# A change to a kernel

A Trainium2 kernel in raw Bass. Each change is traced through the code before it is run; then its result is given, and at the end why.

## The inputs

From the reference program:

~~~python
kernel_name = 'mk_prb_d1_jaxref_r8_f050e0'
~~~

The reference program's inputs, by name, type and shape:

~~~text
L0_attn_x: float32 [2, 1024, 128]
L0_attn_Wq: float32 [128, 128]
L0_attn_Wk: float32 [128, 128]
L0_attn_Wv: float32 [128, 128]
L0_attn_g_scale: float32 []
L0_ffn_g1: float32 [128]
L0_ffn_g2: float32 [128]
L0_ffn_wq: float32 [128, 128]
L0_ffn_wk: float32 [128, 32]
L0_ffn_wv: float32 [128, 32]
L0_ffn_wo: float32 [128, 128]
L0_ffn_gate: float32 [128, 4]
L0_ffn_w1: float32 [4, 128, 384]
L0_ffn_w2: float32 [4, 384, 128]
L0_ffn_w3: float32 [4, 128, 384]
~~~

## The kernel

This version passes the check below. Parts that the changes do not touch are left out, as marked.

~~~python
from contextlib import ExitStack
import concourse.bass as bass
from concourse import mybir
F32 = mybir.dt.float32
F32R = mybir.dt.float32r
ALU = mybir.AluOpType
ACT = mybir.ActivationFunctionType
AX = mybir.AxisListType
P = 128
BATCH, SEQ, DIM = 2, 1024, 128
TILES = BATCH * SEQ // P
SEQ_TILES = SEQ // P
CT = 4
CHUNKS = TILES // CT
CHUNK = CT * P
HEADS, KV_HEADS, HD = 16, 4, 8
GROUP = 4
GROUPS = HEADS // GROUP
ITERS = BATCH * GROUPS
EXPERTS, HIDDEN = 4, 384
HT = HIDDEN // P
QK_HEADS = 2 * HEADS
ROPE_HEADS = HEADS + KV_HEADS
GROUP_ROPE = GROUP + 1
QK_COLS, ROPE_COLS, V_COLS = 2 * DIM, ROPE_HEADS * HD, DIM + KV_HEADS * HD
# ... lines 26 to 28 left out
BIG = 3e38
BANK = 512
HALVES = 2
HALF_COLS = HALVES * HD
PRODUCT_ROWS = 4 * HD
MAX_ROWS = PRODUCT_ROWS + 1
SHIFT_ROW = PRODUCT_ROWS + 1
SCORE_ROWS = SHIFT_ROW + 2
HEAD_ROWS = 64
COS_GROUP_COLS = GROUP * HALF_COLS
# ... lines 39 to 101 stand in the diff
    with ctx:
        def sb(name, shape, dt=F32):
            return ctx.enter_context(nc.sbuf_tensor(name, shape, dt))
        def sem(name):
            return ctx.enter_context(nc.semaphore(name))
        def rounded(ap):
            return ap.bitcast(F32R)
# ... lines 109 to 117 left out
        ident = sb("ident", [P, P])
        mask_q = sb("mask_q", [P, BANK])
# ... lines 120 to 127 left out
        q_cos_t = [sb(f"q_cos_t{i}", [P, 2, SEQ]) for i in range(2)]
        k_cos_t = [sb(f"k_cos_t{i}", [P, 2, SEQ]) for i in range(2)]
# ... lines 130 to 146 stand in the diff
        w_2 = parts_rope[:, 0:EXPERTS * HIDDEN].rearrange("p (e d) -> p e d", d=DIM)
        room = probs[:, :, :, :].rearrange("p a h s -> p (a h s)")
# ... lines 149 to 153 left out
        unit = part(2048, CT * QK_COLS)
# ... lines 155 to 160 left out
        hidden = [part(2048 + 1536 * i, HT * CHUNK).rearrange("p (h n) -> p h n", h=HT) for i in range(2)]
# ... lines 162 to 169 left out
        neg_abs_g = sb("neg_abs_g", [P, 1])
        cos_shift = sb("cos_shift", [P, 2 * SEQ // P])
# ... lines 172 to 179 stand in the diff
        wqkv_landed = sem("wqkv_landed")
        small_landed = sem("small_landed")
# ... lines 182 to 185 left out
        buffers_cleared = sem("buffers_cleared")
        rows_cleared = sem("rows_cleared")
# ... lines 188 to 199 left out
        projections_read = sem("projections_read")
# ... lines 201 to 209 left out
        second_halves = sem("second_halves")
        scores_ready = sem("scores_ready")
# ... lines 212 to 225 stand in the diff
            "transposed", "copied", "projected", "residual", "squares", "squares_summed", "cos_added", "all_added")}
        gating_done = {n: sem("gating_" + n) for n in (
            "mean_squares", "rms", "rms_inverse", "normalised", "transposed", "copied", "products", "logits_copied",
            "logits_transposed", "weight_steps", "logit_exps")}
        experts_done = {n: sem("experts_" + n) for n in (
# ... lines 231 to 245 stand in the diff
                    for flat, width in ((parts_cos, width_cos), (parts_rope, width_rope))]
        def rope_columns(c):
            return w_qk[:, QK_COLS:].rearrange("p (g c) -> p g c", g=GROUPS)[:, :, c]
        @block.sync
        def _(sp):
            for c in range(CHUNKS):
                b, t0 = divmod(c * CT, SEQ_TILES)
                src = x[b, t0 * P:(t0 + CT) * P, :].rearrange("(t p) d -> p t d", p=P)
                dst = x_tok[:, c * CHUNK:(c + 1) * CHUNK].rearrange("p (t d) -> p t d", t=CT)
# ... lines 255 to 262 left out
            def copy_rows(signal, to, row, of, first, rows):
                sp.dma_start(to[row:row + rows, :], of[first:first + rows, :]).then_inc(signal, 16)
            def lay_out_queries(signal, to, of):
                for h in range(GROUP):
                    base, first = (h % 2) * HEAD_ROWS, h * HALF_COLS
                    copy_rows(signal, to[:, h // 2, :], base, of, first, HALF_COLS)
                    copy_rows(signal, to[:, h // 2, :], base + HALF_COLS, of, first, HALF_COLS)
            def lay_out_key(signal, to, base, of, first):
                copy_rows(signal, to, base, of, first, HALF_COLS)
# ... lines 272 to 292 stand in the diff
                    for s in range(2):
                        row = i * HEAD_ROWS + SHIFT_ROW + s
                        sp.dma_start(q_cos_t[buffer][row:row + 1, :, :], shift_parts[:, s, :])\
# ... lines 296 to 298 left out
            for it in range(ITERS):
                if it < ITERS - 1:
                    lay_out_rope(it + 1)
                if it == GROUPS:
# ... lines 303 to 314 stand in the diff
                b, t0 = divmod(c * CT, SEQ_TILES)
                dst = out[b, t0 * P:(t0 + CT) * P, :].rearrange("(t p) d -> p t d", p=P)
                sp.wait_ge(experts_done["outputs_summed"], (c + 1) * EXPERTS + 2)
                sp.dma_start(dst, x_tok[:, c * CHUNK:(c + 1) * CHUNK].rearrange("p (t d) -> p t d", t=CT))\
                  .then_inc(experts_done["stored"], 16)
            sp.wait_ge(experts_done["stored"], 16 * CHUNKS)
        @block.gpsimd
        def _(pool):
# ... lines 323 to 327 left out
            diagonal = mask_q[:, BANK - P:BANK]
            pool.affine_select(out=diagonal, in_=diagonal, compare_op=ALU.is_ge, fill=MASKED,
                               base=0, pattern=[[-1, P]], channel_multiplier=1).then_inc(constants_made, 1)
            pool.memset(v_cos_pad[:, :, :, HD:], 0.0).then_inc(buffers_cleared, 1)
# ... lines 332 to 354 stand in the diff
                if c:
                    pool.wait_ge(second_halves, 2 * c)
                table = slice((c % 2) * CT * HD, (c % 2 + 1) * CT * HD)
# ... lines 358 to 362 left out
                half = HD // 2
# ... lines 364 to 371 left out
            def pad_values(it):
# ... lines 373 to 375 left out
                width = KV_HEADS * HD
                for t in range(SEQ_TILES):
                    at = (b * SEQ_TILES + t) * width + g * HD
# ... lines 379 to 382 left out
                for t in range(SEQ_TILES):
                    at = (b * SEQ_TILES + t) * DIM + g * GROUP * HD
# ... lines 385 to 387 left out
            pool.wait_ge(v_copied, CHUNKS)
            pool.wait_ge(projections_read, CHUNKS)
            pool.wait_ge(buffers_cleared, 9)
# ... lines 391 to 405 stand in the diff
            pool.wait_ge(ffn_in_done["cos_added"], ITERS)
            for c in range(CHUNKS):
                chunk = slice(c * CHUNK, (c + 1) * CHUNK)
                pool.wait_ge(ffn_in_done["residual"], c + 1)
                pool.tensor_tensor(x_tok[:, chunk], x_tok[:, chunk], xn[:, chunk], ALU.add)\
                   .then_inc(ffn_in_done["all_added"], 1)
        @block.scalar
        def _(act):
# ... lines 414 to 432 left out
            def project_chunk(c):
                more = c < CHUNKS - 1
# ... lines 435 to 459 left out
            for c in range(CHUNKS):
                project_chunk(c)
# ... lines 462 to 473 stand in the diff
            def copy_attention(c):
                act.wait_ge(ffn_in_done["transposed"], c + 1)
                if c >= 2:
                    act.wait_ge(ffn_in_done["projected"], c - 1)
                act.activation(att_t[c % 2], ps[:, c % 2, :], ACT.Copy).then_inc(ffn_in_done["copied"], 1)
            def square(c):
                act.wait_ge(ffn_in_done["residual"], c + 1)
# ... lines 481 to 492 left out
            for c in range(CHUNKS):
                act.wait_ge(gating_done["transposed"], c + 1)
                act.activation(xf_t[:, c * CHUNK:(c + 1) * CHUNK], ps[:, 4 + c % 2, :], ACT.Copy,
                               scale=g2_col[:, :]).then_inc(gating_done["copied"], 1)
# ... lines 497 to 501 left out
            for c in range(CHUNKS):
                for k in range(EXPERTS * HT):
                    act.wait_ge(experts_done["up_products"], c * (EXPERTS * HT) + (k + 1))
                    act.wait_ge(experts_done["hidden"], c * (EXPERTS * HT) + (k + 1))
                    act.activation(gated[k % 2], ps[:, k % 2, :], ACT.Silu).then_inc(experts_done["silus"], 1)
        @block.vector
        def _(dve):
            step0 = [0]
            def link(ins):
# ... lines 511 to 517 stand in the diff
                dve.wait_ge(x_landed[t // CT], 16)
                ins = dve.bn_stats(stat[:, t, :], x_tok[:, t * DIM:(t + 1) * DIM])
            link(ins)
            dve.tensor_tensor(s_mean[:, :], stat[:, :, 1], stat[:, :, 4], ALU.add).then_inc(dve_steps_stats, 1)
            dve.tensor_tensor(s_diff[:, :], stat[:, :, 1], stat[:, :, 4], ALU.subtract).then_inc(dve_steps_stats, 1)
# ... lines 523 to 541 left out
            def project_chunk(c):
# ... lines 543 to 550 left out
                width = CT * KV_HEADS * HD
# ... lines 552 to 575 left out
                dve.tensor_tensor(rounded(cos_parts[:, :, 1, :]), unit_h, cos_parts[:, :, 0, :], ALU.subtract)\
                   .then_inc(second_halves, 1)
# ... lines 578 to 648 stand in the diff
            q_cols, k_cols = rope_columns(slice(0, GROUP * HD)), rope_columns(slice(GROUP * HD, GROUP_ROPE * HD))
            dve.tensor_scalar(q_cols, q_cols, g1_col[:, :], float(HD) ** -0.5, ALU.mult, ALU.mult)\
               .then_inc(weights_scaled, 1)
            dve.tensor_scalar(k_cols, k_cols, g1_col[:, :], None, ALU.mult).then_inc(weights_scaled, 1)
            dve.tensor_scalar(w_v[:, DIM:V_COLS], w_v[:, DIM:V_COLS], g1_col[:, :], None, ALU.mult)\
               .then_inc(weights_scaled, 1)
            dve.tensor_scalar(neg_abs_g[:, :], g_col[:, :], -1.0, None, ALU.mult).then_inc(cos_shift_steps, 1)
# ... lines 656 to 661 left out
            dve.tensor_copy(rounded(shift_parts[:, 0, :]), cos_shift[:, :]).then_inc(cos_shift_steps, 1)
# ... lines 663 to 666 left out
            dve.wait_ge(xt_in_psum, 1)
            stage_xn(1)
# ... lines 669 to 696 stand in the diff
                dve.tensor_tensor(xn[:, chunk], xn[:, chunk], ps[:, 2 + c % 2, :], ALU.add)\
                   .then_inc(ffn_in_done["residual"], 1)
            def sum_squares(c):
                dve.wait_ge(ffn_in_done["squares"], c + 1)
                dve.tensor_reduce(sum_sq[:, c * CT:(c + 1) * CT], f_stage[c % 2].rearrange("p (t d) -> p t d", t=CT),
                                  AX.X, ALU.add).then_inc(ffn_in_done["squares_summed"], 1)
# ... lines 703 to 765 left out
            def add_expert(c, e):
# ... lines 767 to 769 left out
                for t in range(CT):
                    acc_t = x_tok[:, c * CHUNK + t * DIM:c * CHUNK + (t + 1) * DIM]
                    at = (c * CT + t) * EXPERTS + e
# ... lines 773 to 791 left out
        def _(pe):
# ... lines 793 to 798 left out
            def project_chunk(c):
                pe.wait_ge(xt_ready, c + 1)
                pe.wait_ge(projections_read, c)
                for t in range(CT):
                    pe.matmul(ps[:, t, 0:QK_COLS + ROPE_COLS], xn_t[:, t * P:(t + 1) * P], w_qk[:, :],
                              start=True, stop=True)
                for t in range(CT):
# ... lines 806 to 824 stand in the diff
                        if kind == "cos":
                            at = tile * QK_HEADS * HALF_COLS + g * 2 * COS_GROUP_COLS
                            src = parts_cos[:, at:at + 2 * COS_GROUP_COLS]
                        else:
# ... lines 829 to 857 stand in the diff
                    i, a = h % 2, h // 2
                    rows = slice(i * HEAD_ROWS, i * HEAD_ROWS + SCORE_ROWS)
                    if kind == COS:
                        keys, queries = k_cos_t[it % 2][rows, a, :], q_cos_t[it % 2][rows, a, :]
                    else:
                        keys, queries = k_causal_t[it % 2][rows, :], q_causal_t[it % 2][rows, a, :]
                    at = a * width if len(heads) == GROUP else 0
                    ins = pe.matmul(slot(n)[:, i, at:at + width], rounded(keys[:, j * P:(j + 1) * P]),
# ... lines 866 to 886 stand in the diff
            pe.wait_ge(weights_scaled, 3)
            for c in range(CHUNKS):
# ... lines 889 to 922 stand in the diff
                for t in range(CT):
                    ins = pe.transpose(ps[:, c % 2, t * P:(t + 1) * P], att_causal[:, c * CT + t, :], ident[:, :])
                ins.then_inc(ffn_in_done["transposed"], 1)
            def project_out(c):
                pe.wait_ge(ffn_in_done["copied"], c + 1)
                if c >= 2:
                    pe.wait_ge(ffn_in_done["residual"], c - 1)
# ... lines 930 to 932 left out
                ins.then_inc(ffn_in_done["projected"], 1)
            pe.wait_ge(rest_landed, 32)
            pe.wait_ge(expert_weights_landed, 48)
            pe.wait_ge(probs_ready, ITERS * STEPS)
            transpose_attention(0)
# ... lines 938 to 944 stand in the diff
            project_out(3)
            def up(c, k):
                e, h = divmod(k, HT)
                tokens = xf_t[:, c * CHUNK:(c + 1) * CHUNK]
                pe.wait_ge(experts_done["hidden"], c * (EXPERTS * HT) + k + 1)
# ... lines 950 to 1019 left out
~~~

## The check

Each version is built for the chip and then run in the instruction-level simulator with its race detector on. The run must end, and the outputs must be finite and agree with the reference within bounds. A version can fail by a data race, a semaphore race, a deadlock, NaN or inf, wrong values, a read of memory that it has not written, or a refusal by the build. The simulator fills memory that was never written with NaN and refuses most reads of bytes that still belong to an earlier tile. The race detector takes semaphore waits and drains, with what follows from them, as order. Queue order serves between TensorE's matmuls and transposes, except in the row-tile case below; on another engine it does not order a compute instruction's write after an earlier compute instruction's read, whatever the distance. It also counts as data races, when nothing orders them, two engines on one PSUM bank and 32-partition quadrant, reads included; two matmuls from different row tiles of one tiling mode into one bank and quadrant; and two Pool instructions in which different Q7 cores both read or both write the same 16 partitions, the cores being counted from each operand's start partition. A wait on an engine's compute instruction covers its earlier compute instructions. Most reads of SBUF or PSUM bytes last written under another tensor's name are refused, padding included.

## Change 1, to the kernel above

~~~diff
--- before.py
+++ after.py
@@ -39,63 +39,87 @@
 ROPE_GROUP_COLS = GROUP_ROPE * HALF_COLS
 PAIRS = ((0, 1), (2, 3))
 ALL = (0, 1, 2, 3)
-COS_STEPS = [(j, pair, half * BANK, BANK) for j in range(SEQ_TILES) for half in range(2) for pair in PAIRS]
-CAUSAL_STEPS = []
-for _j in range(SEQ_TILES):
-    for _half in range(_j // CT, 2):
+COS, CAUSAL = 0, 1
+ALL_STEPS = [(COS, half, j, pair, half * BANK, BANK) for half in range(2) for j in range(SEQ_TILES) for pair in PAIRS]
+COS_STEPS = len(ALL_STEPS)
+for _half in range(2):
+    for _j in range((_half + 1) * CT):
         _q0 = max(_j * P, _half * BANK)
         _width = (_half + 1) * BANK - _q0
-        CAUSAL_STEPS += [(_j, heads, _q0, _width) for heads in ((ALL,) if _width <= 256 else PAIRS)]
-STEPS = len(COS_STEPS) + len(CAUSAL_STEPS)
-COS, CAUSAL = 0, 1
-ALL_STEPS = [(COS, *step) for step in COS_STEPS] + [(CAUSAL, *step) for step in CAUSAL_STEPS]
-UNITS = []
-for _n, (_kind, _j, _heads, _q0, _width) in enumerate(ALL_STEPS):
-    _half = _q0 // BANK
-    if UNITS and UNITS[-1][:3] == (_kind, _j, _half):
-        UNITS[-1] = (_kind, _j, _half, _n)
+        ALL_STEPS += [(CAUSAL, _half, _j, heads, _q0, _width) for heads in ((ALL,) if _width <= 256 else PAIRS)]
+STEPS = len(ALL_STEPS)
+UNITS, UNIT_OF_STEP, LAST_STEP = [], [], []
+for _n, _step in enumerate(ALL_STEPS):
+    if UNITS and UNITS[-1] == _step[:3]:
+        LAST_STEP[-1] = _n
     else:
-        UNITS.append((_kind, _j, _half, _n))
+        UNITS.append(_step[:3])
+        LAST_STEP.append(_n)
+    UNIT_OF_STEP.append(len(UNITS) - 1)
 UNITS_AN_ITERATION = len(UNITS)
 COS_UNITS = sum(u[0] == COS for u in UNITS)
 MASKS = SEQ_TILES
-def unit_index(kind, j, half):
-    return next(n for n, u in enumerate(UNITS) if u[:3] == (kind, j, half))
-def units_through(kind, j):
-    return unit_index(kind, j, 1) + 1
-FILLS = [((0, 0, 128, True), (2, 0, 384, True)), ((1, 0, 256, True), (5, 512, 256, True)), ((3, 0, 512, True),),
-         ((4, 512, 128, True), (6, 512, 384, True)), ((7, 512, 512, True),),
-         ((4, 0, 512, False),), ((5, 0, 512, False),), ((6, 0, 512, False),), ((7, 0, 512, False),)]
-MAXIMA = [("max", pair[i], fill) for pair in PAIRS for fill in FILLS for i in range(2)]
-PAIR_FILLS = len(MAXIMA) // 2
-EARLY = 14
-FIRST_JOBS = [("cos", 0, 0), ("cos", 0, 1), ("rope", 0, 0), ("rope", 0, 1)] + [(k, 0, h, f) for k, h, f in MAXIMA[:EARLY]]
+PROB_SLOTS = 4
+LAST_OF_HALF = [n for n, u in enumerate(UNITS) if n + 1 == len(UNITS) or UNITS[n + 1][:2] != u[:2]]
+def on_diagonal(unit):
+    kind, half, j = UNITS[unit]
+    return kind == CAUSAL and half == j // CT
+def unit_steps(iters):
+    at = []
+    for n in range(iters * UNITS_AN_ITERATION):
+        it, u = divmod(n, UNITS_AN_ITERATION)
+        step = it * STEPS + LAST_STEP[u] + (3 if on_diagonal(u) else 2)
+        if n:
+            step = max(step, at[-1] + (3 if UNITS[u][2] == 0 else 1))
+        at.append(step)
+    return at
+UNIT_STEP = unit_steps(ITERS)
+UNITS_AT = {step: n for n, step in enumerate(UNIT_STEP)}
+END = UNIT_STEP[-1] + 1
+MAX_FILLS = [((4, 0, 512, False),), ((5, 0, 512, False),), ((6, 0, 512, False),), ((7, 0, 512, False),),
+             ((0, 0, 128, True), (2, 0, 384, True)), ((1, 0, 256, True), (5, 512, 256, True)), ((3, 0, 512, True),),
+             ((4, 512, 128, True), (6, 512, 384, True)), ((7, 512, 512, True),)]
+MAX_JOBS = [(pair, fill) for fill in range(len(MAX_FILLS)) for pair in range(2)]
+EARLY = 10
+FIRST_JOBS = [("cos", 0, 0), ("cos", 0, 1), ("rope", 0, 0), ("rope", 0, 1)]
+EARLY_STEPS = (30, 32, 34, 35, 41, 42, 46, 48, 49, 51)
+MAX_STEPS = (8, 10, 12, 14, 16, 18, 19, 22)
 def jobs_of(it):
-    last = it == ITERS - 1
-    cos = [("out_causal", it - 1, 1)] if it else []
-    if not last:
-        cos += [("rope", it + 1, 0), ("rope", it + 1, 1)]
-    cos += [(k, it, h, f) for k, h, f in MAXIMA[EARLY:PAIR_FILLS]] + [("neg_max", it, 0)]
-    cos += [(k, it, h, f) for k, h, f in MAXIMA[PAIR_FILLS:]] + [("neg_max", it, 1)]
-    steps = 26
-    out = [(5 + n * (steps - 5) // len(cos), job) for n, job in enumerate(cos)]
-    if not last:
-        out += [(27, ("cos", it + 1, 0)), (29, ("cos", it + 1, 1))]
-    out += [(34, ("out_cos", it, 0)), (36, ("out_cos", it, 1))]
-    if not last:
-        out += [(37 + n, (k, it + 1, h, f)) for n, (k, h, f) in enumerate(MAXIMA[:EARLY])]
-    out += [(50, ("out_causal", it, 0))]
+    more = it < ITERS - 1
+    out = []
+    if it == 0:
+        out += [(4 + n, ("max", 0, n)) for n in range(EARLY)]
+    out += [(step, ("max", it, EARLY + n)) for n, step in enumerate(MAX_STEPS)]
+    if it:
+        out += [(24, ("out", it - 1, 3))]
+    out += [(24, ("out", it, 0)), (26, ("neg_max", it, 0)), (37, ("out", it, 1)), (46, ("out", it, 2))]
+    if more:
+        out += [(3, ("rope", it + 1, 0)), (4, ("rope", it + 1, 1)), (26, ("cos", it + 1, 0)), (28, ("cos", it + 1, 1))]
+        out += [(step, ("max", it + 1, n)) for n, step in enumerate(EARLY_STEPS)]
     return sorted(out, key=lambda x: x[0])
-JOBS = [(0, job) for job in FIRST_JOBS]
+JOBS = [(-1, job) for job in FIRST_JOBS]
 for _it in range(ITERS):
     JOBS += [(_it * STEPS + step, job) for step, job in jobs_of(_it)]
-JOBS += [(ITERS * STEPS + 4, ("out_causal", ITERS - 1, 1))]
+JOBS += [(END, ("out", ITERS - 1, 3))]
+JOBS_AT = {}
+for _n, (_step, _job) in enumerate(JOBS):
+    JOBS_AT.setdefault(_step, []).append(_n)
+AUX_BANKS = (6, 7, 5)
+FIRST_FILL, FILL_BANK, READ_BEFORE = [], [], []
+_last = {}
+for _step, (_kind, _it, _a) in JOBS:
+    FIRST_FILL.append(len(FILL_BANK))
+    for _i in range(2 if _kind == "max" else 1):
+        _m = len(FILL_BANK)
+        FILL_BANK.append(AUX_BANKS[_m % 2 if _m < len(FIRST_JOBS) else (_m + 1) % 3])
+        READ_BEFORE.append(_last.get(FILL_BANK[-1], 0))
+        _last[FILL_BANK[-1]] = _m + 1
+FILLS = len(FILL_BANK)
 JOB_OF = {job: n for n, (step, job) in enumerate(JOBS)}
-N_FIRST = len(FIRST_JOBS)
-def last_max(it, pair):
-    kind, head, fill = MAXIMA[(pair + 1) * PAIR_FILLS - 1]
-    return JOB_OF[(kind, it, head, fill)]
-LAID = {"cos": 16 * 5 * GROUP, "rope": 16 * (2 * GROUP + 6), "neg_max": 16 * 2}
+def fills_through(*job):
+    n = JOB_OF[job]
+    return FIRST_FILL[n] + (2 if job[0] == "max" else 1)
+LAID = {"cos": 16 * 5 * GROUP, "rope": 16 * (2 * GROUP + 6), "neg_max": 16 * GROUP}
 def build(nc, x, wq_cos, wk_cos, wv_cos, g_scale, g1, g2, wq, wk, wv, wo, gate, w1, w2, w3,
           cos_table, sin_table, out):
     ctx = ExitStack()
@@ -130,17 +154,17 @@
         q_causal_t = [sb(f"q_causal_t{i}", [P, 2, SEQ]) for i in range(2)]
         k_causal_t = [sb(f"k_causal_t{i}", [P, SEQ]) for i in range(2)]
         parts_t = {n: sb(f"parts_t_{n}", [P, SEQ]) for n in ("cos", "rope")}
-        neg_max_t = sb("neg_max_t", [32, 2, P])
+        neg_max_t = sb("neg_max_t", [2 * GROUP * SEQ_TILES, P])
         v_cos_pad = sb("v_cos_pad", [P, SEQ_TILES, GROUP, 32])
         v_causal_pad = [sb(f"v_causal_pad{i}", [P, SEQ_TILES, 32]) for i in range(2)]
         neg_piece = sb("neg_piece", [P, GROUP, SEQ_TILES, 2])
-        neg_max = sb("neg_max", [P, 2, 2, SEQ_TILES])
-        neg_max_parts = sb("neg_max_parts", [P, 2, P])
+        neg_max = sb("neg_max", [P, GROUP, SEQ_TILES])
+        neg_max_parts = sb("neg_max_parts", [P, P])
         out_t = sb("out_t", [P, SEQ])
         recip = sb("recip", [P, 2, CT, GROUP])
         att_cos = sb("att_cos", [P, SEQ_TILES, GROUP * HD])
         att_causal = sb("att_causal", [P, TILES, DIM])
-        probs = sb("probs", [P, 2, GROUP, SEQ])
+        probs = sb("probs", [P, PROB_SLOTS, GROUP, BANK])
         masked_scores = sb("masked_scores", [P, 2, BANK], mybir.dt.bfloat16)
         w_1 = parts_cos[:, 0:EXPERTS * HIDDEN].rearrange("p (e h) -> p e h", e=EXPERTS)
         w_3 = parts_cos[:, EXPERTS * HIDDEN:2 * EXPERTS * HIDDEN].rearrange("p (e h) -> p e h", e=EXPERTS)
@@ -172,8 +196,9 @@
         shift_parts = sb("shift_parts", [P, 2, 2 * SEQ // P])
         unused = sb("unused", [P, 3])
         ps = ctx.enter_context(nc.psum_tensor("ps", [P, 8, BANK], F32))
-        acc = ps[:, 4:6, :]
-        aux = [ps[:, 6 + i, :] for i in range(2)]
+        acc = ps[:, 4, :]
+        def aux(fill):
+            return ps[:, FILL_BANK[fill], :]
         def slot(n):
             return ps[:, 2 * (n % 2):2 * (n % 2) + 2, :]
         x_landed = [sem(f"x_landed{i}") for i in range(CHUNKS)]
@@ -212,14 +237,14 @@
         probs_ready = sem("probs_ready")
         masked_zeroed = sem("masked_zeroed")
         value_units_done = sem("value_units_done")
-        acc_halves_copied = sem("acc_halves_copied")
+        sums_copied = sem("sums_copied")
         aux_filled = sem("aux_filled")
         aux_read = sem("aux_read")
         neg_max_steps = sem("neg_max_steps")
         recips_ready = sem("recips_ready")
         cos_laid = [sem(f"cos_laid{i}") for i in range(2)]
         rope_laid = [sem(f"rope_laid{i}") for i in range(2)]
-        neg_max_laid = [sem(f"neg_max_laid{i}") for i in range(2)]
+        neg_max_laid = sem("neg_max_laid")
         v_cos_padded = sem("v_cos_padded")
         v_causal_padded = sem("v_causal_padded")
         ffn_in_done = {n: sem("ffn_in_" + n) for n in (
@@ -231,15 +256,20 @@
             "up_products", "silus", "hidden", "down_products", "outputs_summed", "stored")}
         block = ctx.enter_context(nc.Block())
         def step_scores(n):
-            kind, j, heads, q0, width = ALL_STEPS[n % STEPS]
+            kind, half, j, heads, q0, width = ALL_STEPS[n % STEPS]
             if len(heads) == 2:
                 return slot(n)[:, :, 0:width]
             return slot(n)[:, :, 0:2 * width].rearrange("p i (a n) -> p i a n", a=2)
+        def unit_probs(unit):
+            return probs[:, unit % PROB_SLOTS, :, :]
         def step_probs(n):
-            kind, j, heads, q0, width = ALL_STEPS[n % STEPS]
+            it, step = divmod(n, STEPS)
+            kind, half, j, heads, q0, width = ALL_STEPS[step]
+            lo = q0 - half * BANK
+            to = unit_probs(it * UNITS_AN_ITERATION + UNIT_OF_STEP[step])
             if len(heads) == 2:
-                return probs[:, j % 2, heads[0]:heads[0] + 2, q0:q0 + width]
-            return probs[:, j % 2, :, q0:q0 + width].rearrange("p (a i) n -> p i a n", i=2)
+                return to[:, heads[0]:heads[0] + 2, lo:lo + width]
+            return to[:, :, lo:lo + width].rearrange("p (a i) n -> p i a n", i=2)
         def halves_of(c):
             width_cos, width_rope = CT * QK_HEADS * HALF_COLS, CT * ROPE_HEADS * HALF_COLS
             return [flat[:, c * width:(c + 1) * width].rearrange("p (h s d) -> p h s d", s=HALVES, d=HD)
@@ -272,21 +302,21 @@
                 copy_rows(signal, to, base + HALF_COLS, of, first + HD, HD)
                 copy_rows(signal, to, base + HALF_COLS + HD, of, first, HD)
             def lay_out_cos(it):
-                sp.wait_ge(aux_read, JOB_OF[("cos", it, 1)] + 3)
+                sp.wait_ge(aux_read, fills_through("cos", it, 1))
                 if it >= 2:
-                    sp.wait_ge(scores_ready, (it - 2) * STEPS + len(COS_STEPS))
+                    sp.wait_ge(scores_ready, (it - 2) * STEPS + COS_STEPS)
                 for h in range(GROUP):
                     lay_out_key(cos_laid[it % 2], k_cos_t[it % 2][:, h // 2, :], (h % 2) * HEAD_ROWS, parts_t["cos"],
                                 COS_GROUP_COLS + h * HALF_COLS)
                 lay_out_queries(cos_laid[it % 2], q_cos_t[it % 2], parts_t["cos"])
             def lay_out_rope(it):
-                sp.wait_ge(aux_read, JOB_OF[("rope", it, 1)] + 3)
+                sp.wait_ge(aux_read, fills_through("rope", it, 1))
                 if it >= 2:
                     sp.wait_ge(scores_ready, (it - 1) * STEPS)
                 for i in range(2):
                     lay_out_key(rope_laid[it % 2], k_causal_t[it % 2], i * HEAD_ROWS, parts_t["rope"], COS_GROUP_COLS)
                 lay_out_queries(rope_laid[it % 2], q_causal_t[it % 2], parts_t["rope"])
-            sp.wait_ge(rows_cleared, 16)
+            sp.wait_ge(rows_cleared, 8)
             sp.wait_ge(cos_shift_steps, 5)
             for buffer in range(2):
                 for i in range(2):
@@ -303,12 +333,11 @@
                     sp.dma_start(w_1, w1.rearrange("e i h -> i e h")).then_inc(expert_weights_landed, 16)
                     sp.dma_start(w_3, w3.rearrange("e i h -> i e h")).then_inc(expert_weights_landed, 16)
                     sp.dma_start(w_2, w2.rearrange("e (h i) d -> i (e h) d", i=P)).then_inc(expert_weights_landed, 16)
-                for a in range(2):
-                    sp.wait_ge(aux_read, JOB_OF[("neg_max", it, a)] + 3)
-                    for i in range(2):
-                        row = i * HEAD_ROWS + SHIFT_ROW
-                        sp.dma_start(q_causal_t[it % 2][row:row + 2, a, :], neg_max_t[16 * i:16 * i + 16, a, :])\
-                          .then_inc(neg_max_laid[a], 16)
+                sp.wait_ge(aux_read, fills_through("neg_max", it, 0))
+                for h in range(GROUP):
+                    row = (h % 2) * HEAD_ROWS + SHIFT_ROW
+                    sp.dma_start(q_causal_t[it % 2][row:row + 2, h // 2, :], neg_max_t[16 * h:16 * h + 16, :])\
+                      .then_inc(neg_max_laid, 16)
                 if it < ITERS - 1:
                     lay_out_cos(it + 1)
             for c in range(CHUNKS):
@@ -332,23 +361,18 @@
             pool.memset(v_causal_pad[0][:, :, HD:], 0.0).then_inc(buffers_cleared, 1)
             pool.memset(v_causal_pad[1][:, :, HD:], 0.0).then_inc(buffers_cleared, 1)
             pool.memset(neg_piece[:, :, :, :], BIG).then_inc(buffers_cleared, 1)
-            pool.memset(neg_max_parts[:, :, :], 0.0).then_inc(buffers_cleared, 1)
+            pool.memset(neg_max_parts[:, :], 0.0).then_inc(buffers_cleared, 1)
             pool.memset(w_gate[:, EXPERTS:], 0.0).then_inc(buffers_cleared, 1)
             pool.wait_ge(buffers_cleared, 6)
             pool.memset(v_cos_pad[:, :, :, HD:HD + 1], 1.0).then_inc(buffers_cleared, 1)
             pool.memset(v_causal_pad[0][:, :, HD:HD + 1], 1.0).then_inc(buffers_cleared, 1)
             pool.memset(v_causal_pad[1][:, :, HD:HD + 1], 1.0).then_inc(buffers_cleared, 1)
             pool.wait_ge(buffers_cleared, 9)
-            zeros = [(t, i, 0.0) for t in (q_cos_t[0], q_causal_t[0], q_cos_t[1], q_causal_t[1]) for i in range(2)]
-            ones = [(t, i, 1.0) for t in (k_cos_t[0], k_cos_t[1]) for i in range(2)]
-            for n, (t, i, value) in enumerate(zeros + ones):
-                rows = slice(i * HEAD_ROWS + PRODUCT_ROWS, (i + 1) * HEAD_ROWS)
-                pool.memset(t[rows, :, :], value).then_inc(rows_cleared, 1)
-                pool.wait_ge(rows_cleared, n + 1)
-            for n, (t, i) in enumerate((t, i) for t in k_causal_t for i in range(2)):
-                rows = slice(i * HEAD_ROWS + PRODUCT_ROWS, (i + 1) * HEAD_ROWS)
-                pool.memset(t[rows, :], 1.0).then_inc(rows_cleared, 1)
-                pool.wait_ge(rows_cleared, n + 13)
+            for i in range(2):
+                pool.memset(q_cos_t[i][:, :, :], 0.0).then_inc(rows_cleared, 1)
+                pool.memset(k_cos_t[i][:, :, :], 1.0).then_inc(rows_cleared, 1)
+                pool.memset(q_causal_t[i][:, :, :], 0.0).then_inc(rows_cleared, 1)
+                pool.memset(k_causal_t[i][:, :], 1.0).then_inc(rows_cleared, 1)
             pool.wait_ge(tables_landed, 32)
             for c in range(CHUNKS):
                 pool.wait_ge(rope_input_ready, c + 1)
@@ -391,15 +415,15 @@
             pad_values(0)
             for it in range(ITERS):
                 b, g = it // GROUPS, it % GROUPS
-                for j in range(SEQ_TILES):
+                for u in (u for u in range(UNITS_AN_ITERATION) if on_diagonal(u)):
+                    kind, half, j = UNITS[u]
                     if j == 2 and it < ITERS - 1:
                         pad_values(it + 1)
-                    kind, tile, half, last_step = UNITS[unit_index(CAUSAL, j, j // CT)]
-                    pool.wait_ge(probs_ready, it * STEPS + last_step + 1)
-                    triangle = probs[:, j % 2, :, j * P:(j + 1) * P]
+                    pool.wait_ge(probs_ready, it * STEPS + LAST_STEP[u] + 1)
+                    triangle = unit_probs(it * UNITS_AN_ITERATION + u)[:, :, (j % CT) * P:(j % CT + 1) * P]
                     pool.affine_select(out=triangle, in_=triangle, compare_op=ALU.is_ge, fill=0.0, base=0,
                                        pattern=[[0, GROUP], [1, P]], channel_multiplier=-1).then_inc(masked_zeroed, 1)
-                pool.wait_ge(aux_read, JOB_OF[("out_cos", it, 1)] + 3)
+                pool.wait_ge(aux_read, fills_through("out", it, 1))
                 x_heads = x_tok[:, :].rearrange("p (t d) -> p t d", d=DIM)[
                     :, b * SEQ_TILES:(b + 1) * SEQ_TILES, g * GROUP * HD:(g + 1) * GROUP * HD]
                 pool.tensor_tensor(x_heads, x_heads, att_cos[:, :, :], ALU.add).then_inc(ffn_in_done["cos_added"], 1)
@@ -462,12 +486,9 @@
             load_table(0, ACT.Exp)
             for n in range(ITERS * STEPS):
                 it = n // STEPS
-                kind, j, heads, q0, width = ALL_STEPS[n % STEPS]
-                tile = it * 2 * SEQ_TILES + kind * SEQ_TILES + j
-                if q0 == max(0, kind * j * P) and heads[0] == 0 and tile >= 2:
-                    old_it, old = divmod(tile - 2, 2 * SEQ_TILES)
-                    act.wait_ge(value_units_done, old_it * UNITS_AN_ITERATION
-                                + units_through(old // SEQ_TILES, old % SEQ_TILES))
+                number = it * UNITS_AN_ITERATION + UNIT_OF_STEP[n % STEPS]
+                if number >= PROB_SLOTS and (n % STEPS == 0 or UNIT_OF_STEP[n % STEPS - 1] != UNIT_OF_STEP[n % STEPS]):
+                    act.wait_ge(value_units_done, number - PROB_SLOTS + 1)
                 act.wait_ge(scores_ready, n + 1)
                 act.activation(step_probs(n), step_scores(n), ACT.Exp).then_inc(probs_ready, 1)
             load_table(1, ACT.Sqrt)
@@ -511,7 +532,7 @@
                 step0[0] += 1
                 ins.then_inc(dve_steps_stats, 1)
                 dve.wait_ge(dve_steps_stats, step0[0])
-            for s, n in ((aux_read, 2), (experts_done["hidden"], 2), (experts_done["down_products"], 2),
+            for s, n in ((experts_done["hidden"], 2), (experts_done["down_products"], 2),
                          (experts_done["outputs_summed"], 2)):
                 dve.sem_inc(s, n)
             for t in range(TILES):
@@ -578,71 +599,86 @@
                 dve.wait_ge(first_halves, 2 * c + 2)
                 dve.tensor_tensor(rounded(rope_parts[:, :, 1, :]), rope_a.rearrange("p (h d) -> p h d", d=HD),
                                   rope_parts[:, :, 0, :], ALU.subtract).then_inc(second_halves, 1)
-            def empty_bank(n):
-                kind, it, a = JOBS[n][1][:3]
-                k = n % 2
-                dve.wait_ge(aux_filled, n + 1)
+            def empty_max(m, it, head, fill):
+                at = 0
+                if MAX_FILLS[fill][0][3]:
+                    dve.wait_ge(aux_read, m - 1)
+                dve.wait_ge(aux_filled, m + 1)
+                for t, key, keys, diagonal in MAX_FILLS[fill]:
+                    to, scores = neg_piece[:, head, t, key // BANK:key // BANK + 1], aux(m)[:, at:at + keys]
+                    if diagonal:
+                        ins = dve.tensor_tensor_reduce(
+                            out=masked_scores[:, head % 2, at:at + keys], in0=scores, in1=mask_q[:, BANK - keys:BANK],
+                            scale=-1.0, scalar=BIG, op0=ALU.add, op1=ALU.min, accum_out=to)
+                    else:
+                        ins = dve.tensor_reduce(to, scores, AX.X, ALU.max, negate=True)
+                    at += keys
+                ins.then_inc(aux_read, 1)
+            def normalise(m, it, which):
+                b, g = it // GROUPS, it % GROUPS
+                half = which % 2
+                if which // 2 == COS:
+                    if it and half == 0:
+                        dve.wait_ge(ffn_in_done["cos_added"], it)
+                    dst = att_cos[:, half * CT:(half + 1) * CT, :]
+                else:
+                    tile = b * SEQ_TILES + half * CT
+                    dst = att_causal[:, tile:tile + CT, g * GROUP * HD:(g + 1) * GROUP * HD]
+                o = aux(m).rearrange("p (t h d) -> p t h d", t=CT, h=GROUP)
+                dve.wait_ge(aux_filled, m + 1)
+                dve.reciprocal(recip[:, which % 2, :, :], o[:, :, :, HD]).then_inc(recips_ready, 1)
+                recips[0] += 1
+                dve.wait_ge(recips_ready, recips[0])
+                dve.tensor_tensor(dst.rearrange("p t (h d) -> p t h d", h=GROUP), o[:, :, :, 0:HD],
+                                  recip[:, which % 2, :, :].unsqueeze(3).to_broadcast([P, CT, GROUP, HD]),
+                                  ALU.mult).then_inc(aux_read, 1)
+            recips = [0]
+            def empty_banks(n):
+                kind, it, a = JOBS[n][1]
+                m = FIRST_FILL[n]
                 if kind in ("cos", "rope"):
                     rows = 2 * COS_GROUP_COLS if kind == "cos" else ROPE_GROUP_COLS
                     if it >= 1:
                         laid, each = (cos_laid, LAID["cos"]) if kind == "cos" else (rope_laid, LAID["rope"])
                         dve.wait_ge(laid[(it - 1) % 2], ((it - 1) // 2 + 1) * each)
-                    dve.tensor_copy(parts_t[kind][0:rows, a * BANK:(a + 1) * BANK], aux[k][0:rows, :])\
+                    dve.wait_ge(aux_filled, m + 1)
+                    dve.tensor_copy(parts_t[kind][0:rows, a * BANK:(a + 1) * BANK], aux(m)[0:rows, :])\
                        .then_inc(aux_read, 1)
                 elif kind == "neg_max":
                     if it >= 1:
-                        dve.wait_ge(neg_max_laid[a], it * LAID["neg_max"])
-                    dve.tensor_copy(neg_max_t[:, a, :], aux[k][0:32, 0:P]).then_inc(aux_read, 1)
+                        dve.wait_ge(neg_max_laid, it * LAID["neg_max"])
+                    dve.wait_ge(aux_filled, m + 1)
+                    dve.tensor_copy(neg_max_t[:, :], aux(m)[0:2 * GROUP * SEQ_TILES, 0:P]).then_inc(aux_read, 1)
                 elif kind == "max":
-                    fill, at = JOBS[n][1][3], 0
-                    for t, key, keys, on_diagonal in fill:
-                        to, scores = neg_piece[:, a, t, key // BANK:key // BANK + 1], aux[k][:, at:at + keys]
-                        if on_diagonal:
-                            ins = dve.tensor_tensor_reduce(
-                                out=masked_scores[:, k, at:at + keys], in0=scores, in1=mask_q[:, BANK - keys:BANK],
-                                scale=-1.0, scalar=BIG, op0=ALU.add, op1=ALU.min, accum_out=to)
-                        else:
-                            ins = dve.tensor_reduce(to, scores, AX.X, ALU.max, negate=True)
-                        at += keys
-                    ins.then_inc(aux_read, 1)
+                    pair, fill = MAX_JOBS[a]
+                    for i in range(2):
+                        empty_max(m + i, it, 2 * pair + i, fill)
+                    if a == len(MAX_JOBS) - 1:
+                        shift_of_maxima(m + 2, it)
                 else:
-                    b, g = it // GROUPS, it % GROUPS
-                    if kind == "out_cos":
-                        if it:
-                            dve.wait_ge(ffn_in_done["cos_added"], it)
-                        dst = att_cos[:, a * CT:(a + 1) * CT, :]
-                        count = it * 4 + a + 1
-                    else:
-                        dst = att_causal[:, b * SEQ_TILES + a * CT:b * SEQ_TILES + (a + 1) * CT,
-                                         g * GROUP * HD:(g + 1) * GROUP * HD]
-                        count = it * 4 + a + 3
-                    o = aux[k].rearrange("p (t h d) -> p t h d", t=CT, h=GROUP)
-                    dve.reciprocal(recip[:, k, :, :], o[:, :, :, HD]).then_inc(recips_ready, 1)
-                    dve.wait_ge(recips_ready, count)
-                    dve.tensor_tensor(dst.rearrange("p t (h d) -> p t h d", h=GROUP), o[:, :, :, 0:HD],
-                                      recip[:, k, :, :].unsqueeze(3).to_broadcast([P, CT, GROUP, HD]),
-                                      ALU.mult).then_inc(aux_read, 1)
-            def shift_of_maxima(n, it, a):
-                dve.wait_ge(aux_read, n + 1 + 2)
-                whole = neg_max[:, a, :, :]
-                dve.tensor_tensor(whole, neg_piece[:, 2 * a:2 * a + 2, :, 0], neg_piece[:, 2 * a:2 * a + 2, :, 1],
+                    normalise(m, it, a)
+            def shift_of_maxima(read, it):
+                dve.wait_ge(aux_read, read)
+                dve.tensor_tensor(neg_max[:, :, :], neg_piece[:, :, :, 0], neg_piece[:, :, :, 1],
                                   ALU.min).then_inc(neg_max_steps, 1)
-                halves = neg_max_parts[:, a, 0:32].rearrange("p (i s t) -> p s i t", i=2, s=HALVES)
-                dve.wait_ge(neg_max_steps, it * 6 + 3 * a + 1)
+                halves = neg_max_parts[:, 0:2 * GROUP * SEQ_TILES].rearrange("p (h s t) -> p s h t", h=GROUP, s=HALVES)
+                dve.wait_ge(neg_max_steps, it * 3 + 1)
                 if it:
-                    dve.wait_ge(aux_filled, JOB_OF[("neg_max", it - 1, a)] + 1)
-                dve.tensor_copy(rounded(halves[:, 0]), whole).then_inc(neg_max_steps, 1)
-                dve.wait_ge(neg_max_steps, it * 6 + 3 * a + 2)
-                dve.tensor_tensor(rounded(halves[:, 1]), whole, halves[:, 0], ALU.subtract).then_inc(neg_max_steps, 1)
-            def copy_acc(it, kind, half):
-                last = unit_index(kind, SEQ_TILES - 1 if kind == COS or half else CT - 1, half)
-                dve.wait_ge(value_units_done, it * UNITS_AN_ITERATION + last + 1)
+                    dve.wait_ge(aux_filled, fills_through("neg_max", it - 1, 0))
+                dve.tensor_copy(rounded(halves[:, 0]), neg_max[:, :, :]).then_inc(neg_max_steps, 1)
+                dve.wait_ge(neg_max_steps, it * 3 + 2)
+                dve.tensor_tensor(rounded(halves[:, 1]), neg_max[:, :, :], halves[:, 0], ALU.subtract)\
+                   .then_inc(neg_max_steps, 1)
+            def copy_sums(n):
+                it, u = divmod(n, UNITS_AN_ITERATION)
+                kind, half, j = UNITS[u]
+                which = 2 * kind + half
+                dve.wait_ge(value_units_done, n + 1)
                 if kind == CAUSAL:
-                    dve.wait_ge(aux_filled, JOB_OF[("out_cos", it, half)] + 1)
+                    dve.wait_ge(aux_filled, fills_through("out", it, half))
                 elif it:
-                    dve.wait_ge(aux_filled, JOB_OF[("out_causal", it - 1, half)] + 1)
-                dve.tensor_copy(out_t[:, half * BANK:(half + 1) * BANK], acc[:, half, :])\
-                   .then_inc(acc_halves_copied, 1)
+                    dve.wait_ge(aux_filled, fills_through("out", it - 1, 2 + half))
+                dve.tensor_copy(out_t[:, half * BANK:(half + 1) * BANK], acc).then_inc(sums_copied, 1)
             stage_xn(0)
             dve.wait_ge(wqkv_landed, 96)
             dve.wait_ge(small_landed, 48)
@@ -669,28 +705,14 @@
             for c in range(CHUNKS):
                 project_chunk(c)
                 if c == 1:
-                    empty_bank(0)
-                    empty_bank(1)
+                    for n in range(len(FIRST_JOBS)):
+                        empty_banks(n)
             dve.wait_ge(buffers_cleared, 9)
-            for n in range(2, N_FIRST):
-                empty_bank(n)
-            job = N_FIRST
-            for n in range(ITERS * STEPS + 8):
-                it, step = divmod(n, STEPS)
-                if it < ITERS and step == 32:
-                    copy_acc(it, COS, 0)
-                elif it < ITERS and step == 33:
-                    copy_acc(it, COS, 1)
-                elif it < ITERS and step == 47:
-                    copy_acc(it, CAUSAL, 0)
-                elif it and step == 3:
-                    copy_acc(it - 1, CAUSAL, 1)
-                while job < len(JOBS) and JOBS[job][0] == n:
-                    empty_bank(job)
-                    kind, of, a = JOBS[job][1][:3]
-                    if kind == "max" and job == last_max(of, a // 2):
-                        shift_of_maxima(job, of, a // 2)
-                    job += 1
+            for n in range(END + 1):
+                for job in JOBS_AT.get(n, []):
+                    empty_banks(job)
+                if n in UNITS_AT and UNITS_AT[n] % UNITS_AN_ITERATION in LAST_OF_HALF:
+                    copy_sums(UNITS_AT[n])
             def add_attention(c):
                 chunk = slice(c * CHUNK, (c + 1) * CHUNK)
                 dve.wait_ge(ffn_in_done["projected"], c + 1)
@@ -806,19 +828,33 @@
                     v_out = ps[:, 4 + t // 2, (t % 2) * V_COLS:(t % 2 + 1) * V_COLS]
                     ins = pe.matmul(v_out, xn_t[:, t * P:(t + 1) * P], w_v[:, :], start=True, stop=True)
                 ins.then_inc(projected, 1)
-            def fill_bank(n):
-                kind, it, a = JOBS[n][1][:3]
+            def fill_banks(n):
+                kind, it, a = JOBS[n][1]
                 b, g = it // GROUPS, it % GROUPS
-                k = n % 2
-                if kind == "max" and JOBS[n][1][3] == FILLS[0] and a == 0:
-                    pe.wait_ge(rope_laid[it % 2], (it // 2 + 1) * LAID["rope"])
-                elif kind == "neg_max":
-                    pe.wait_ge(neg_max_steps, it * 6 + 3 * a + 3)
-                elif kind == "out_cos":
-                    pe.wait_ge(acc_halves_copied, it * 4 + a + 1)
-                elif kind == "out_causal":
-                    pe.wait_ge(acc_halves_copied, it * 4 + a + 3)
-                pe.wait_ge(aux_read, n + 1)
+                m = FIRST_FILL[n]
+                if kind == "max":
+                    pair, fill = MAX_JOBS[a]
+                    if a == 0:
+                        pe.wait_ge(rope_laid[it % 2], (it // 2 + 1) * LAID["rope"])
+                    pe.wait_ge(aux_read, max(READ_BEFORE[m], READ_BEFORE[m + 1]))
+                    at = 0
+                    for t, key, keys, diagonal in MAX_FILLS[fill]:
+                        at += keys
+                        for i in range(2):
+                            rows = slice(i * HEAD_ROWS, i * HEAD_ROWS + MAX_ROWS)
+                            ins = pe.matmul(aux(m + i)[:, at - keys:at],
+                                            rounded(q_causal_t[it % 2][rows, pair, t * P:(t + 1) * P]),
+                                            rounded(k_causal_t[it % 2][rows, key:key + keys]),
+                                            start=True, stop=True, skip_group_check=True)
+                            if (t, key) == MAX_FILLS[fill][-1][:2]:
+                                ins.then_inc(aux_filled, 1)
+                    return
+                if kind == "neg_max":
+                    pe.wait_ge(neg_max_steps, it * 3 + 3)
+                elif kind == "out":
+                    pe.wait_ge(sums_copied, it * 4 + a + 1)
+                if READ_BEFORE[m]:
+                    pe.wait_ge(aux_read, READ_BEFORE[m])
                 if kind in ("cos", "rope"):
                     for t in range(CT):
                         tile = b * SEQ_TILES + a * CT + t
@@ -829,29 +865,21 @@
                             at = tile * ROPE_HEADS * HALF_COLS + g * ROPE_GROUP_COLS
                             src = parts_rope[:, at:at + ROPE_GROUP_COLS]
                         rows = 2 * COS_GROUP_COLS if kind == "cos" else ROPE_GROUP_COLS
-                        ins = pe.transpose(aux[k][0:rows, t * P:(t + 1) * P], src, ident[:, :])
+                        ins = pe.transpose(aux(m)[0:rows, t * P:(t + 1) * P], src, ident[:, :])
                 elif kind == "neg_max":
-                    ins = pe.transpose(aux[k][:, 0:P], neg_max_parts[:, a, :], ident[:, :])
-                elif kind == "max":
-                    rows, at = slice((a % 2) * HEAD_ROWS, (a % 2) * HEAD_ROWS + MAX_ROWS), 0
-                    for t, key, keys, on_diagonal in JOBS[n][1][3]:
-                        ins = pe.matmul(aux[k][:, at:at + keys],
-                                        rounded(q_causal_t[it % 2][rows, a // 2, t * P:(t + 1) * P]),
-                                        rounded(k_causal_t[it % 2][rows, key:key + keys]),
-                                        start=True, stop=True, skip_group_check=True)
-                        at += keys
+                    ins = pe.transpose(aux(m)[:, 0:P], neg_max_parts[:, :], ident[:, :])
                 else:
                     for t in range(CT):
-                        lo = (a * CT + t) * P
-                        ins = pe.transpose(aux[k][:, t * P:(t + 1) * P], out_t[:, lo:lo + P], ident[:, :])
+                        lo = (a % 2 * CT + t) * P
+                        ins = pe.transpose(aux(m)[:, t * P:(t + 1) * P], out_t[:, lo:lo + P], ident[:, :])
                 ins.then_inc(aux_filled, 1)
             def score_step(n):
                 it = n // STEPS
-                kind, j, heads, q0, width = ALL_STEPS[n % STEPS]
+                kind, half, j, heads, q0, width = ALL_STEPS[n % STEPS]
                 if n % STEPS == 0:
                     pe.wait_ge(cos_laid[it % 2], (it // 2 + 1) * LAID["cos"])
-                if kind == CAUSAL and j == 0 and q0 == 0:
-                    pe.wait_ge(neg_max_laid[heads[0] // 2], (it + 1) * LAID["neg_max"])
+                if n % STEPS == COS_STEPS:
+                    pe.wait_ge(neg_max_laid, (it + 1) * LAID["neg_max"])
                 if n >= 2:
                     pe.wait_ge(probs_ready, n - 1)
                 for h in heads:
@@ -866,21 +894,20 @@
                                     rounded(queries[:, q0:q0 + width]), start=True, stop=True, skip_group_check=True)
                 ins.then_inc(scores_ready, 1)
             def value_unit(n):
-                it = n // UNITS_AN_ITERATION
-                kind, j, half, last_step = UNITS[n % UNITS_AN_ITERATION]
-                pe.wait_ge(probs_ready, it * STEPS + last_step + 1)
+                it, u = divmod(n, UNITS_AN_ITERATION)
+                kind, half, j = UNITS[u]
+                pe.wait_ge(probs_ready, it * STEPS + LAST_STEP[u] + 1)
                 if j == 0:
-                    if kind == CAUSAL or it:
-                        pe.wait_ge(acc_halves_copied, it * 4 + half + (1 if kind == CAUSAL else -1))
+                    if n:
+                        pe.wait_ge(sums_copied, it * 4 + 2 * kind + half)
                     if half == 0:
                         pe.wait_ge(v_causal_padded if kind == CAUSAL else v_cos_padded, it + 1)
-                if kind == CAUSAL and half == j // CT:
+                if on_diagonal(u):
                     pe.wait_ge(masked_zeroed, it * MASKS + j + 1)
-                lo, hi = max(half * BANK, j * P if kind == CAUSAL else 0), (half + 1) * BANK
-                at = lo - half * BANK
+                lo = (j % CT) * P if on_diagonal(u) else 0
                 for h in range(GROUP):
                     v = v_causal_pad[it % 2][:, j, :] if kind == CAUSAL else v_cos_pad[:, j, h, :]
-                    ins = pe.matmul(acc[32 * h:32 * h + 32, half, at:at + hi - lo], v, probs[:, j % 2, h, lo:hi],
+                    ins = pe.matmul(acc[32 * h:32 * h + 32, lo:], v, unit_probs(n)[:, h, lo:],
                                     start=j == 0, stop=True, skip_group_check=True)
                 ins.then_inc(value_units_done, 1)
             transpose_xn(0)
@@ -889,34 +916,23 @@
                 project_chunk(c)
                 if c == 2:
                     pe.wait_ge(second_halves, 4)
-                    fill_bank(0)
-                    fill_bank(1)
-                    pe.wait_ge(aux_read, 3)
+                    for n in range(len(FIRST_JOBS)):
+                        fill_banks(n)
+                    pe.wait_ge(aux_read, len(FIRST_JOBS) - 1)
                 if c < CHUNKS - 1:
                     transpose_xn(c + 1)
-            fill_bank(2)
-            fill_bank(3)
             pe.wait_ge(cos_shift_rows_laid, 16 * 8)
-            pe.wait_ge(rows_cleared, 16)
+            pe.wait_ge(rows_cleared, 8)
             pe.wait_ge(second_halves, 2 * CHUNKS)
+            pe.wait_ge(projections_read, CHUNKS)
             pe.wait_ge(buffers_cleared, 9)
-            job, units = N_FIRST, 0
-            for n in range(ITERS * STEPS + 8):
+            for n in range(END + 1):
                 if n < ITERS * STEPS:
                     score_step(n)
-                if n == 1:
-                    for first in range(4, N_FIRST):
-                        fill_bank(first)
-                while job < len(JOBS) and JOBS[job][0] == n:
-                    fill_bank(job)
-                    job += 1
-                while units < ITERS * UNITS_AN_ITERATION:
-                    kind, j, half, last_step = UNITS[units % UNITS_AN_ITERATION]
-                    lag = 3 if kind == CAUSAL and half == j // CT else 2
-                    if units // UNITS_AN_ITERATION * STEPS + last_step + lag > n:
-                        break
-                    value_unit(units)
-                    units += 1
+                for job in JOBS_AT.get(n, []):
+                    fill_banks(job)
+                if n in UNITS_AT:
+                    value_unit(UNITS_AT[n])
             def transpose_attention(c):
                 if c >= 2:
                     pe.wait_ge(ffn_in_done["copied"], c - 1)
@@ -938,7 +954,7 @@
             transpose_attention(1)
             project_out(0)
             project_out(1)
-            pe.wait_ge(aux_read, len(JOBS) + 2)
+            pe.wait_ge(aux_read, FILLS)
             transpose_attention(2)
             project_out(2)
             transpose_attention(3)
~~~

### Trace

1. Hunks, in the diff's order.
- Constants: `ALL_STEPS` becomes half-major, with new `UNITS`, `UNIT_STEP`, `JOBS` and `FILL_BANK`, and `AUX_BANKS` (6, 7, 5).
- Allocations: `neg_max_t` [64,128], `neg_max_parts` [P,128], `neg_max` [P,4,8], `probs` as four 512-column slots.
- PSUM: `acc` is bank 4 only, and bank 5 joins the aux banks.
- Semaphores: `sums_copied`, and a single `neg_max_laid`.
- `step_probs` and `unit_probs` index by slot.
- sync: new `aux_read` targets, four shift DMAs, `rows_cleared` 8.
- gpsimd: eight whole-tensor memsets, masks on slots.
- scalar: slot reuse wait.
- vector: the initial `aux_read` increment goes; new `empty_max`, `normalise`, `copy_sums`.
- tensor: `fill_banks` with two-bank max jobs, one accumulator, a new `projections_read` wait, a tail wait on `FILLS`.

2. Schedule numbers. Cos has 2·8·2 = 32 steps. Causal half 0 has widths 512, 384, 256, 128, giving 2+2+1+1 = 6 steps. Half 1 gives 10+2+1+1 = 14. `STEPS` = 52 and there are 16+4+8 = 28 units. `LAST_OF_HALF` is 7, 15, 19, 27. `unit_steps` gives u0=3, u7=17, u8=20, u9=21, u15=33, u16=36, u17=38, u18=39, u19=40, u20=43, u21=44, u24=50, u27=54, and the next iteration's u0=57, u1=58, u2=59. The values rise strictly, so `UNITS_AT` loses none.

3. Sizes. `probs` is 4·4·512 = 8192 elements, as 2·4·1024 was. The other two shift buffers shrink. No space is added.

4. Whole-tensor memsets. Could they erase laid rows, or let Pool cores collide? All eight start at partition 0, so each core keeps its own partitions, and the eight tensors differ. sync waits `rows_cleared, 8` before its first shift-row DMA, and the printed layouts follow it. The tensor queue waits for 8 too. Key rows 0–31 are overwritten; row 32 stays q=0, k=1; rows 33–34 are k=1 and the shift. Closed by `sp.wait_ge(rows_cleared, 8)`.

5. First jobs. Fills 0–3 use banks 6, 7, 6, 7. Fill 2 waits `aux_read` 1, fill 3 waits 2. The vector queue empties all four after its chunk 1; the tensor queue fills them after chunk 2, once `second_halves` is 4. Tiles 0–7 are chunks 0 and 1, so the sources exist. The next `transpose_xn(3)` waits `aux_read` 3. Its bank is in left-out lines. The old wait was 3 with a starting 2, which covered only the read of bank 6; now count 3 covers fill 2, the last use of bank 6. The two agree.

6. Bank 5 and bank 4. Fill 4 (`rope`,1,0 at step 3) takes `AUX_BANKS[5%3]` = bank 5 with `READ_BEFORE` 0. Is the last V projection there still being read? The added `pe.wait_ge(projections_read, CHUNKS)` is the same kind of wait that `project_chunk` uses before overwriting banks 0–5. It closes bank 4 for `acc` as well.

7. Rotation. Max job 0 is fills 5, 6 in banks 6, 7, with `READ_BEFORE` 3 and 4, and it waits for 4. Fill 7 (`rope`,1,1) takes bank 5 and waits 5. In general fill m waits for m−2 reads, so fill m−3 has been read. The two row tiles of a max job write different banks, and a later row tile reuses a bank only after that wait. `aux_filled` rises on each bank's last matmul, m before m+1. No same-bank overlap remains.

8. Max job order. In iteration 0 the sort puts job 10 at step 8, before jobs 5–9. Does `shift_of_maxima` run too early? Job 17 is at step 22, after step 13, so all 18 are done; it waits `aux_read` m+2. Job 0 is first and holds the `rope_laid` wait. Later iterations run jobs 0–9 at steps 30–51 and the rest at 8–22.

9. Vector writes after its own accesses. `masked_scores[:, head % 2]`: the fill waits `aux_read, m - 1`, so fill m−2 and older are complete, and its previous writer is no newer. `neg_piece` of the next iteration is written after the wait `neg_max_steps, it*3+1`, which covers the read. `neg_max` is rewritten after a wait on a later `aux_read`, covering the third step. `recip` alternates 0,1,0,1; the intervening `recips_ready` wait covers the read two jobs back. Each of these holds.

10. Shift layout. Column h·16+s·8+t becomes row h·16+s·8+t; `neg_max_t[16h:16h+16]` holds 2048 values, exactly two rows of 1024, s first. Head 2·pair+i matches row i, plane pair. Four DMAs give 64 per iteration; the next copy waits `it * 64`, so increments of two iterations do not mix. They write rows 33–34, while max matmuls read 0–32. The first causal step (32) waits for 64·(it+1), and `neg_max` fills at 26.

11. Accumulator. `sums_copied` counts 1..4 per iteration. u8 waits 1, u16 waits 2, u20 waits 3, the next u0 waits 4. `out` fills at steps 24, 37, 46 and next 24 come after copies at 17, 33, 40, 54. `copy_sums` for u19 waits for out 0 filled (24), for u27 out 1 (37), for the next u7 out 2 (46), for the next u15 out 3 (step 24 there, before 33). `out_t` is thus never overwritten early. `start=j == 0` covers all 512 columns, since u16 and u20 both begin at lo 0; by the Trainium skill's PSUM page that clears the quadrant's bits, and each head owns one quadrant.

12. Probability slots. The exp of unit U waits for unit U−4. Score step n waits for exp n−2, so `UNIT_STEP[U-4]` must be at most first(U)+1. U=20: 36 ≤ 39. U=24: 43 ≤ 47. U=27: 47 ≤ 52. U=28: 50 ≤ 53. U=32: 57 ≤ 61. No cycle. Pool's masking is covered because the value unit waited for `masked_zeroed`. Columns: j=5 has q0=640, lo 128, the same as `(j % CT) * P`; the triangle is at 128 too.

13. Pool counts. Diagonal units go j = 0..7 once each, matching `it * MASKS + j + 1`. `pad_values` runs once, at j=2; its waits are left out, but there are still 28 units with the 16 cos units first. `att_cos` is read after out 1, and the next half 0 waits for `cos_added`.

14. Sync order. In iteration it: rope(it+1) at steps 3–4, neg_max at 26, cos(it+1) at 26–28. No wait points to a later step of a blocked queue. The aliases `w_1`, `w_3` occupy 3072 of batch 0's 4096 columns of `parts_cos`, and `w_2` 1536 of 2560 in `parts_rope`; both are finished by iteration 4.

15. Tail. END is one past the last unit, both loops include it, and the final `out` job finds `sums_copied` 32. `pe.wait_ge(aux_read, FILLS)` with 45 fills an iteration makes 360, with no starting offset left. Later uses of banks 4 and 5 follow it.

16. Weighing. No printed line leads to a fault. The riskiest access is the first fill of bank 5 with no `aux_read` wait, closed by `pe.wait_ge(projections_read, CHUNKS)`; next is the four-slot reuse, closed by `act.wait_ge(value_units_done, number - PROB_SLOTS + 1)`. What remains uncertain is the left-out lines around `transpose_xn` and `pad_values`. The forecast is a pass.

Verdict before the run: it passes the check (chance of passing: 86 in 100).

### Result

The version passed the check. It also gave the right result on a Trainium2 chip.

## Why change 1 passed

A near version failed with a data race:

~~~text
RaceCondition: Single-core race (core 0)
WRITE(masked_scores) without proper synchronization with prior op WRITE(masked_scores) which is DVE instruction #130, but this WRITE is only synchronized with DVE instructions through #129.
[cut]
~~~

From that version to this one:

~~~diff
--- before.py
+++ after.py
@@ -602,4 +602,6 @@
             def empty_max(m, it, head, fill):
                 at = 0
+                if MAX_FILLS[fill][0][3]:
+                    dve.wait_ge(aux_read, m - 1)
                 dve.wait_ge(aux_filled, m + 1)
                 for t, key, keys, diagonal in MAX_FILLS[fill]:
~~~

The easiest place to break is the scratch output `masked_scores[:, head % 2, at:at + keys]`. Nothing printed reads it, but fills m and m−2 of neighbouring diagonal max jobs write the same half.

A max job waits for `max(READ_BEFORE[m], READ_BEFORE[m + 1])`, which in the three-bank rotation is m−1 for its first fill m. So `dve.wait_ge(aux_filled, m + 1)` already carries the read of fill m−2 for the even head. The odd head's fill is m+1. It inherits only the same m−1 reads, which leaves out fill m−1, the previous odd-head writer.

`dve.wait_ge(aux_read, m - 1)`, with m that fill's own number, supplies the missing order. `aux_read` rises once per fill, in order, so the wait covers fill m−2.

The near version lacks only this wait and its `if`. Its message names a write of `masked_scores` against DVE instruction #130, with order only through #129. The pair is likely two odd-head fills of adjacent diagonal jobs; the message does not name the later instruction. The rule that queue position alone does not order these writes comes from the message. The near version on a chip: not run.

The trace in hindsight. The forecast was right. Step 9 decided it: it quotes `aux_read, m - 1` and closes the write after write on `masked_scores`, though without noting that only the odd head lacks the order. Step 7 is false in "In general fill m waits for m−2 reads": the first fill of a max pair waits for m−1, as fill 5 waits for 4. Step 16 ranked bank 5 and the slot reuse as riskiest; the near run points to the access of step 9. Steps 5 and 13 rested partly on left-out lines, the bank of `transpose_xn(3)` and the waits of `pad_values`; the pass shows no fault there in the simulator, and the chip run gave the right result.

To carry over. When a rotation goes from two banks to three and two fills share one wait, check each scratch half indexed by parity for the second fill of the pair. The bank wait that orders the first may stop one fill short of the second's previous writer.
